# A change to a kernel

A Trainium2 kernel in raw Bass. Each change is traced through the code before it is run; then its result is given, and at the end why.

## The inputs

From the reference program:

~~~python
kernel_name = 'mk_xattn_ffn_d1_seqx_r8_fab4b9'
~~~

The reference program's inputs, by name, type and shape:

~~~text
x: float32 [32, 64, 512]
ctx_4096: float32 [32, 64, 512]
L0_ffn_gate_w: float32 [16, 512]
L0_ffn_w_gate_up: float32 [16, 256, 512]
L0_ffn_w_down: float32 [16, 512, 128]
L0_ffn_shared_w_gate_up: float32 [1024, 512]
L0_ffn_shared_w_down: float32 [512, 512]
~~~

## The kernel

This version passes the check below. Parts that the changes do not touch are left out, as marked.

~~~python
from contextlib import ExitStack
import numpy as np
import concourse.bass as bass
from concourse import mybir
F32 = mybir.dt.float32
F32R = mybir.dt.float32r
I32 = mybir.dt.int32
U32 = mybir.dt.uint32
ALU = mybir.AluOpType
ACT = mybir.ActivationFunctionType
AX = mybir.AxisListType
P = 128
SEQS, L, D = 32, 64, 512
TOKENS = SEQS * L
PAIRS = TOKENS // P
KB = D // P
TOPK = 8
SEGS = 2 * KB
E = 16
INTER = 128
SHARED = 512
SB = SHARED // P
CHOICES = 2
SLOT_TILES = (CHOICES * TOKENS + E * (P - 1)) // P
JW = SLOT_TILES + 1
RING = 4
EXPERT = KB * 2 * INTER + D
DOWN = KB * 2 * INTER
SLOT = 2 * EXPERT
ROWS_LOW, ROWS_HIGH = 4, 8
ROWS = ROWS_LOW + ROWS_HIGH
XG = 6
# ... lines 33 to 47 stand in the diff
    if context and odd:
        re[-1] -= re.sum(0)
# ... lines 50 to 91 stand in the diff
EARLY = 3 + 4 * P
# ... lines 93 to 103 stand in the diff
        "minus_one": np.full((P, 1), -1.0),
    }
    return np.concatenate([values[n].astype(np.float32) for n, _ in CONSTANTS], axis=1)
def build(nc, x, ctx, consts, gate, w_experts, sh_gu, sh_down, out):
    with ExitStack() as stack:
        def sb(name, shape, dt=F32):
            return stack.enter_context(nc.sbuf_tensor(name, shape, dt))
# ... lines 111 to 116 left out
        def sem(name):
            sems[name] = stack.enter_context(nc.semaphore(name))
            return sems[name]
        def wait(eng, s, value):
            if not (isinstance(value, int) and value <= 0):
                eng.wait_ge(s, value)
        def apart(eng, passed):
            eng.sem_inc(passed, 1)
# ... lines 125 to 128 left out
        at, C = 0, {}
        for name, width in CONSTANTS:
            C[name] = const_sb[:, at:at + width]
            at += width
        resid = sb("resid", [P, PAIRS * D])
        x2T_lo, = over([("x2T_lo", PAIRS * KB * P, F32R)])
        x2T = sb("x2T", [P, PAIRS * KB * P])
# ... lines 136 to 138 left out
        gate_sb = sb("gate_sb", [P, KB * E])
        xg_sb = sb("xg_sb", [P, 2 * D])
        silu_sb = sb("silu_sb", [P, D])
        RAW = KB * 2 * SHARED + SB * D
        shgu_sb, shd_sb, arena = over([("shgu_sb", KB * 2 * SHARED, F32), ("shd_sb", SB * D, F32), ("arena", 21 * D, F32)])
        _, sh_act, act_hi, act_lo, tokens_hi, spare, totals_cumul = over([
            ("shared_raw", RAW, F32), ("sh_act", SB * D, F32), ("act_hi", SB * D, F32R), ("act_lo", SB * D, F32R),
            ("tokens_hi", GT * D, F32R), ("spare", GT * D, F32), ("totals_cumul", D, F32)])
        _, rows_low = over([("rows_below", RAW + 2 * SB * D, F32), ("rows_low", ROWS_LOW * D, F32)])
# ... lines 148 to 151 left out
        def cut():
            b_at[0] += 1
            return arena[:, (b_at[0] - 1) * D:b_at[0] * D]
        ctx_halves = (xgT_hi[:, 0:D], xgT_lo[:, 0:D])
# ... lines 156 to 168 stand in the diff
        totals = totals_cumul[:, 0:E * PAIRS]
        cumul = totals_cumul[:, E * PAIRS:2 * E * PAIRS]
        assert SB * P == D and GT == SB
        def tile_of(tensor, p):
            return tensor[:, bass.ds(p * D, D)]
        def act_block(m):
            return sh_act.rearrange("p (t m n) -> p t m n", t=GT, m=SB)[:, :, m]
        raw = [where[:, 0:EXPERT] for where in (x2T, spare)]
        xg = [where[:, EXPERT:EXPERT + D] for where in (x2T, spare)] + [tile_of(x2T, t) for t in range(GT, 2 * GT)]
        assert EXPERT + D <= GT * D and len(xg) == XG
        y_out = [xg_sb[:, i * D:(i + 1) * D] for i in range(2)]
        xgT_halves = [[half[:, i * D:(i + 1) * D] for half in (xgT_hi, xgT_lo)] for i in range(2)]
# ... lines 181 to 194 left out
        y_in = [x2T[:, i * D:(i + 1) * D] for i in range(2 * GT)]
# ... lines 196 to 203 left out
        shift = [sb(f"shift{i}", [P, 1]) for i in range(2)]
        top_v = sb("top_v", [P, SEGS * TOPK])
# ... lines 206 to 211 stand in the diff
        r_idxf = sb("r_idxf", [P, CHOICES * PAIRS])
        r_exp = sb("r_exp", [P, PAIRS])
        r_sum = sb("r_sum", [P, PAIRS])
        r_w = sb("r_w", [P, CHOICES * PAIRS])
        chosen = [xg_sb[:, k * PAIRS * E:(k + 1) * PAIRS * E] for k in range(CHOICES)]
        chosen_any = xg_sb[:, 2 * PAIRS * E:3 * PAIRS * E]
        route_tmp = xg_sb[:, 3 * PAIRS * E:4 * PAIRS * E]
        e_before = sb("e_before", [P, E])
        e_count = sb("e_count", [P, E])
        e_tiles = sb("e_tiles", [P, E])
        e_cum = sb("e_cum", [P, E])
        e_start = sb("e_start", [P, E])
        pos_f = sb("pos_f", [P, CHOICES * PAIRS])
        pos_i = sb("pos_i", [P, CHOICES * PAIRS], I32)
        tile_e = sb("tile_e", [P, JW])
        tile_i, tile_slot = sb("tile_i", [P, JW], I32), sb("tile_slot", [P, JW], I32)
# ... lines 228 to 236 stand in the diff
        gate_loaded, shgu_loaded, shd_loaded = sem("gate_loaded"), sem("shgu_loaded"), sem("shd_loaded")
        x2_stored = [sem("x2_stored0"), sem("x2_stored1")]
# ... lines 239 to 241 left out
        root_ready = [sem("x_root_ready"), sem("resid_root_ready")]
        rstd_ready = [sem("x_rstd_ready"), sem("resid_rstd_ready")]
# ... lines 244 to 259 stand in the diff
        route_step, route_diff, route_exp = sem("route_step"), sem("route_diff"), sem("route_exp")
        chosen_ready, counts_psum = sem("chosen_ready"), sem("counts_psum")
# ... lines 262 to 283 left out
        dve_passed, pool_passed = sem("dve_passed"), sem("pool_passed")
# ... lines 285 to 296 left out
        def segs(ap):
            return ap.rearrange("p (s l) -> p s l", s=SEGS)
        def live(n, d):
            return n is None or 0 <= n + d < PAIRS
        def pair(h, b, d):
            return 2 * h + (b + d), (b + d) % 2
        def half(h, b, d):
            return h + (b + d) // 2
        def run(iteration):
            for n in range(-2, PAIRS + 3):
                iteration(n // 2, n % 2, n)
        block = stack.enter_context(nc.Block())
        @block.sync
# ... lines 310 to 316 stand in the diff
            def iteration(h, b, n):
                if live(n, 2) and n != -2:
                    load_pair(h + 1, b)
                if live(n, -2):
                    p, pb = pair(h, b, -2)
                    sp.wait_ge(x2n_ready, p + 1)
                    sp.dma_start(x2_rows[bass.ds(p * P, P), :], x2n[pb]).then_inc(x2_stored[pb], 16)
                if live(n, 0):
                    for j in range(n * SLOT_TILES // PAIRS, (n + 1) * SLOT_TILES // PAIRS):
                        sp.wait_ge(zeros_ready, 1)
                        sp.dma_start(x_slots[j * P:(j + 1) * P, :], tile_of(x2T, PAIRS - 1)).then_inc(slots_zeroed, 16)
                if n == 2:
                    sp.dma_start(shgu_sb[:, :], sh_gu[:, :]).then_inc(shgu_loaded, 16)
                    sp.dma_start(shd_sb[:, :], sh_down[:, :]).then_inc(shd_loaded, 16)
            sp.dma_start(tile_of(resid, 0), x[0:P, :]).then_inc(x_loaded[0], 16)
            sp.dma_start(const_sb[:, 0:EARLY], consts[:, 0:EARLY]).then_inc(early_loaded, 16)
            sp.dma_start(ctx_in[0], ctx[0:P, :]).then_inc(ctx_loaded[0], 16)
            sp.dma_start(const_sb[:, EARLY:], consts[:, EARLY:]).then_inc(const_loaded, 16)
            sp.dma_start(gate_sb[:, :], gate[:, :]).then_inc(gate_loaded, 16)
            run(iteration)
            for b in range(2):
                sp.wait_ge(x2_stored[b], 16 * PAIRS // 2)
# ... lines 339 to 348 left out
            def store_y(j):
                sp.wait_ge(y_ready, j + 1)
                sp.dma_start(y_rows[j * P:(j + 1) * P, :], y_out[j % 2]).then_inc(y_stored[j % 2], 16)
            all_scattered(sp)
            sp.wait_ge(sh_up_psum, 2 * SB)
# ... lines 354 to 358 left out
            with sp.Fori(0, PAIRS) as t:
                sp.wait_ge(y_added, t + 1)
                sp.wait_ge(sh_added, t + 1)
                sp.dma_start(out[bass.ds(t * P, P), :], tile_of(resid, t)).then_inc(out_stored, 16)
            sp.wait_ge(out_stored, 16 * PAIRS)
        @block.tensor
        def _(pe):
            mm = nc.tensor.matmul
            def split_product(ps, a, b, start, stop):
                terms = ((0, 0), (0, 1), (1, 0))
                for n, (i, k) in enumerate(terms):
                    last = mm(ps, a[i], b[k], start=start and n == 0, stop=stop and n == len(terms) - 1)
# ... lines 371 to 456 stand in the diff
            def shared_half(g, m, part, blocks=range(KB)):
                ps, done, read = ((ps_gate[m % 2], sh_gate_psum, sh_silu), (ps_up, sh_up_psum, sh_act_ready))[part]
                if 0 in blocks:
                    wait(pe, read, g * SB + m + part - 1)
                for c in blocks:
                    col = c * 2 * SHARED + part * SHARED + m * P
                    last = mm(ps[:, :].rearrange("p (t n) -> p t n", t=GT), shgu_sb[:, col:col + P], shared_tokens(g, c),
                              start=c == 0, stop=c == KB - 1)
                if KB - 1 in blocks:
                    last.then_inc(done, 1)
            def shared_down(g, t):
                if t == 0:
                    pe.wait_ge(sh_act_ready, (g + 1) * SB)
                for m in range(SB):
                    last = mm(ps_shared[t][:, :], sh_act[:, (t * SB + m) * P:(t * SB + m + 1) * P],
                              shd_sb[:, m * D:(m + 1) * D], start=m == 0, stop=m == SB - 1)
                last.then_inc(sh_out_psum, 1)
            def split_half(g, m, part):
# ... lines 475 to 478 left out
                first = part * SHARED + m * P
                for c in range(KB):
                    col = c * 2 * SHARED + first
                    last = split_product(ps[:, :].rearrange("p (t n) -> p t n", t=GT),
# ... lines 483 to 486 left out
            def split_down_part(g, t, m):
# ... lines 488 to 491 left out
                last = split_product(ps_shared[t][:, :],
# ... lines 493 to 526 left out
            def transposes(j):
                pe.wait_ge(xg_loaded[j % XG], 16 * (j // XG + 1))
                wait(pe, xgT_lo_ready, j - 1)
                for c in range(KB):
                    cols = slice(c * P, (c + 1) * P)
                    last = nc.tensor.transpose(ps_xgT[j % 2][:, cols], xg[j % XG][:, cols], C["identity"])
# ... lines 533 to 537 left out
            def gate_up(j, at):
                pe.wait_ge(xgT_lo_ready, j + 1)
                for c in range(KB):
                    last = split_product(ps_gu[j % 2][:, 0:2 * INTER],
# ... lines 542 to 547 left out
                nc.tensor.transpose(ps_actT[:, 0:P], act_sb[j % 2], C["identity"]).then_inc(actT_psum, 1)
# ... lines 549 to 555 left out
            at = [weights_at(0)]
# ... lines 557 to 591 left out
        def _(act):
            copy = nc.scalar.copy
            def shared_silu(g, m):
                n = g * SB + m
                act.wait_ge(sh_gate_psum, n + 1)
                wait(act, sh_act_ready, n)
                nc.scalar.activation(silu_sb[:, :], ps_gate[m % 2][:, :], ACT.Silu).then_inc(sh_silu, 1)
# ... lines 599 to 679 stand in the diff
                if n == PAIRS:
                    weights_hi(2, 5)
# ... lines 682 to 684 left out
            copy(matrices_halves[0], C["context"]).then_inc(matrices_hi_ready, 1)
            run(iteration)
            def down_weights_hi(m):
                copy(shd_hi[:, m * D:(m + 1) * D], shd_sb[:, m * D:(m + 1) * D]).then_inc(down_hi_ready, 1)
            def split_tokens_hi(g, tiles=range(GT)):
                for t in tiles:
                    wait(act, sh_up_psum, g * SB if g > 1 else 0)
                    copy(tokens_hi[:, t * D:(t + 1) * D], tile_of(x2T, g * GT + t)).then_inc(tokens_hi_ready, 1)
            def split_act_hi(g, m):
                wait(act, sh_out_psum, g * GT)
                act.wait_ge(sh_act_ready, g * SB + m + 1)
                copy(by_tile(act_halves[0][:, m * D:(m + 1) * D]), act_block(m)).then_inc(act_hi_ready, 1)
            def slots_hi(j):
                act.wait_ge(xgT_psum, j + 1)
                wait(act, gu_psum, j - 1)
                copy(xgT_halves[j % 2][0], ps_xgT[j % 2][:, :]).then_inc(xgT_hi_ready, 1)
# ... lines 701 to 759 left out
        def _(dve):
            tt, ts, stt = nc.vector.tensor_tensor, nc.vector.tensor_scalar, nc.vector.scalar_tensor_tensor
            def shared_multiply(g, m):
                dve.wait_ge(sh_silu, g * SB + m + 1)
                dve.wait_ge(sh_up_psum, g * SB + m + 1)
                tt(act_block(m), by_tile(ps_up[:, :]), by_tile(silu_sb[:, :]), ALU.mult).then_inc(sh_act_ready, 1)
            def moments(which, src, p):
                nc.vector.bn_stats(stats[which][:, :], src).then_inc(stats_done[which], 1)
# ... lines 768 to 790 stand in the diff
                    apart(dve, dve_passed)
# ... lines 792 to 840 stand in the diff
                    dve.wait_ge(ctx_hi_ready, 1)
                    tt(ctx_halves[1], ctx_in[0], ctx_halves[0].bitcast(F32), ALU.subtract).then_inc(ctx_lo_ready, 1)
            run(iteration)
# ... lines 844 to 849 left out
            def by_expert(ap):
                return ap.rearrange("p (t e) -> p t e", e=E)
# ... lines 852 to 855 left out
            dve.wait_ge(logits_ready, PAIRS)
            dve.wait_ge(x2T_kept, PAIRS)
            vals, idx = r_val[:, :].rearrange("p (t v) -> p t v", v=8), r_idx[:, :].rearrange("p (t v) -> p t v", v=8)
            log_t = by_expert(logits[:, :])
            for t in range(PAIRS):
                last = nc.vector.max(vals[:, t], log_t[:, t])
            then(last)
            for t in range(PAIRS):
                last = nc.vector.max_index(idx[:, t], vals[:, t], log_t[:, t])
# ... lines 865 to 869 left out
            for k in range(CHOICES):
                last = tt(by_expert(chosen[k]), over(C["count"][:, 0:E], dims, 1), over(idxf[:, k], dims, 2), ALU.is_equal)
# ... lines 872 to 925 left out
            def rest(dst, src, hi, done, hi_ready, value):
# ... lines 927 to 932 left out
            def split_act_lo(g, m):
                cols = slice(m * D, (m + 1) * D)
# ... lines 935 to 946 left out
            def down_weights_lo(m):
                cols = slice(m * D, (m + 1) * D)
# ... lines 949 to 1004 left out
        def _(pool):
            def root(which, p):
                tt = nc.gpsimd.tensor_tensor
                pool.wait_ge(meanvar_ready[which], p + 1)
                wait(pool, (xn_ready, x2n_ready)[which], p)
                tt(negmean[which][:, :], meanvar[which][:, 0:1], C["minus_one"], ALU.mult)
                tt(veps[which][:, :], meanvar[which][:, 1:2], C["eps"], ALU.add).then_inc(veps_ready[which], 1)
                pool.wait_ge(veps_ready[which], p + 1)
# ... lines 1013 to 1068 stand in the diff
            def load_raw(e):
                nc.gpsimd.dma_start(raw[e % 2], w_experts[:, e * EXPERT:(e + 1) * EXPERT]).then_inc(raw_loaded[e % 2], 16)
# ... lines 1071 to 1129 left out
~~~

## The check

Each version is built for the chip and then run in the instruction-level simulator with its race detector on. The run must end, and the outputs must be finite and agree with the reference within bounds. A version can fail by a data race, a semaphore race, a deadlock, NaN or inf, wrong values, a read of memory that it has not written, or a refusal by the build. The simulator fills memory that was never written with NaN and refuses most reads of bytes that still belong to an earlier tile. The race detector takes semaphore waits and drains, with what follows from them, as order. Queue order serves between TensorE's matmuls and transposes, except in the row-tile case below; on another engine it does not order a compute instruction's write after an earlier compute instruction's read, whatever the distance. It also counts as data races, when nothing orders them, two engines on one PSUM bank and 32-partition quadrant, reads included; two matmuls from different row tiles of one tiling mode into one bank and quadrant; and two Pool instructions in which different Q7 cores both read or both write the same 16 partitions, the cores being counted from each operand's start partition. A wait on an engine's compute instruction covers its earlier compute instructions. Most reads of SBUF or PSUM bytes last written under another tensor's name are refused, padding included.

## Change 1, to the kernel above

~~~diff
--- before.py
+++ after.py
@@ -33,15 +33,17 @@
 GROUPS = 4
 GT = PAIRS // GROUPS
 EPS = 1e-5
+EVEN = 96
+HALF = 64
 TAKEN = -3.0e38
 YTILES = 10
 YBUFS = YTILES * CHOICES
 SPLIT_FIRST = 2
-def spectrum_rows(seq, real):
-    return seq * 32 + np.arange(32) + (0 if real else 64)
+def angles(odd):
+    t, r = np.arange(L)[:, None], np.arange(32)[None, :]
+    return t, np.pi * (2 * r + odd) * t / L
 def forward(odd, context):
-    t, r = np.arange(L)[:, None], np.arange(32)[None, :]
-    angle = np.pi * (2 * r + odd) * t / L
+    t, angle = angles(odd)
     re, im = np.cos(angle), -np.sin(angle)
     if not odd:
         im[:, 0] = (-1.0) ** t[:, 0]
@@ -50,42 +52,33 @@
         im[-1] -= im.sum(0)
     if context and not odd:
         re[-1, 0] += L
-    out = np.zeros((P, P))
+    out = np.stack([re, re + im, re - im] if context else [re + im, re, im])
+    if not odd:
+        out[0, :, 0], out[1, :, 0], out[2, :, 0] = re[:, 0], im[:, 0], im[:, 0]
+    return out
+def inverse(odd, sign, scale):
+    t, angle = angles(odd)
+    re, im = 2 * np.cos(angle).T / L, 2 * np.sin(angle).T / L
+    out = np.stack([re - sign * im, sign * im, -re])
+    if not odd:
+        out[0, 0], out[1, 0], out[2, 0] = 1 / L, (-1.0) ** t[:, 0] / L, 0.0
+    return out * scale
+def mixed(context):
+    (e0, e1, e2), (o0, o1, o2) = forward(0, context), forward(1, context)
+    first, rest = np.concatenate([e0, e1, e2, o0], axis=1), np.zeros((P, P))
     for s in range(2):
-        out[s * L:(s + 1) * L, spectrum_rows(s, True)] = re
-        out[s * L:(s + 1) * L, spectrum_rows(s, False)] = im
-    return out
-def inverse_spectrum(odd, scale):
-    t, r = np.arange(L)[None, :], np.arange(32)[:, None]
-    angle = np.pi * (2 * r + odd) * t / L
-    out = np.zeros((P, P))
+        rest[s * L:(s + 1) * L, s * L:(s + 1) * L] = np.concatenate([o1, o2], axis=1)
+    return np.concatenate([first, first]), rest
+def unmixed():
+    (e0, e1, e2), (o0, o1, o2) = inverse(0, -1, 0.5), inverse(1, -1, 0.5)
+    rest = np.zeros((P, P))
     for s in range(2):
-        out[spectrum_rows(s, True), s * L:(s + 1) * L] = 2 * np.cos(angle) / L * scale
-        out[spectrum_rows(s, False), s * L:(s + 1) * L] = 2 * np.sin(angle) / L * scale
-    return out
-def inverse(odd, swapped, sign, scale):
-    t, r = np.arange(L)[None, :], np.arange(32)[:, None]
-    angle = np.pi * (2 * r + odd) * t / L
-    if swapped:
-        re = sign * 2 * np.sin(angle) / L
-        im = -re
-        if not odd:
-            re[0], im[0] = 0.0, 0.0
-    else:
-        re = 2 * np.cos(angle) / L
-        im = re.copy()
-        if not odd:
-            re[0], im[0] = 1 / L, (-1.0) ** t[0] / L
-    out = np.zeros((P, P))
-    for s in range(2):
-        out[spectrum_rows(s, True), s * L:(s + 1) * L] = re * scale
-        out[spectrum_rows(s, False), s * L:(s + 1) * L] = im * scale
-    return out
+        rest[s * L:(s + 1) * L, s * L:(s + 1) * L] = np.concatenate([o1, o2])
+    return np.concatenate([e0, e1, e2, o0]), rest
 CONSTANTS = [
     ("minus_half", 1), ("eps", 1), ("minus_one", 1),
-    ("even", P), ("odd", P), ("context", 2 * P),
-    ("corr_plain", P), ("corr_swapped", P),
-    ("out_even_plain", P), ("out_even_swapped", P), ("out_odd", P),
+    ("first", P), ("rest", P), ("context", 2 * P),
+    ("corr", L), ("out_first", L), ("out_rest", P),
     ("identity", P), ("earlier", P), ("ones", P), ("count", P), ("tile_edge", E),
     ("token", PAIRS),
 ]
@@ -93,11 +86,9 @@
 def constants():
     p = np.arange(P)
     values = {
-        "even": forward(0, False), "odd": forward(1, False),
-        "context": np.concatenate([forward(0, True), forward(1, True)], axis=1),
-        "corr_plain": inverse(0, False, 1, 1.0), "corr_swapped": inverse(0, True, 1, 1.0),
-        "out_even_plain": inverse(0, False, 1, 0.5), "out_even_swapped": inverse(0, True, -1, 0.5),
-        "out_odd": inverse_spectrum(1, 0.5),
+        "first": mixed(False)[0], "rest": mixed(False)[1], "context": np.concatenate(mixed(True), axis=1),
+        "corr": np.concatenate([inverse(0, 1, 1.0).reshape(96, L), np.zeros((32, L))]),
+        "out_first": unmixed()[0], "out_rest": unmixed()[1],
         "identity": np.eye(P), "earlier": np.triu(np.ones((P, P)), 1), "ones": np.ones((P, P)),
         "count": np.tile(p, (P, 1)), "tile_edge": np.tile(np.where(np.arange(E) > 0, P * np.arange(E), -1), (P, 1)),
         "token": p[:, None] + P * np.arange(PAIRS)[None, :], "minus_half": np.full((P, 1), -0.5), "eps": np.full((P, 1), EPS),
@@ -156,13 +147,12 @@
         matrices_halves = (xgT_hi[:, D:D + 2 * P], xgT_lo[:, D:D + 2 * P])
         ctx_in = [cut(), cut()]
         xn = silu_sb[:, :]
-        ctx_even, ctx_even_sw = [cut(), cut()], [cut(), cut()]
-        ctx_odd_re, ctx_odd_im = [cut(), cut()], [cut(), cut()]
-        prod_plain, prod_swapped = cut(), cut()
+        ctx_first = [[cut() for _ in range(2)] for _ in range(3)]
+        ctx_rest = [cut() for _ in range(3)]
+        products_in = [cut(), cut()]
         expz, lagw, lagwT = cut(), cut(), cut()
         out_prod = [cut(), cut()]
-        odd_prod = cut()
-        w_odd_sw = cut()
+        w_rest = cut()
         x2n = [cut(), cut()]
         x2T_tile = [xg_sb[:, 0:D], xg_sb[:, D:2 * D]]
         assert b_at[0] == 21
@@ -206,6 +196,7 @@
         top_e = sb("top_e", [P, SEGS * TOPK])
         top_s = sb("top_s", [P, SEGS])
         top_r = sb("top_r", [P, SEGS])
+        top_neg = sb("top_neg", [P, SEGS])
         logits = sb("logits", [P, PAIRS * E])
         r_val = sb("r_val", [P, PAIRS * 8])
         r_idx = sb("r_idx", [P, PAIRS * 8], U32)
@@ -228,9 +219,10 @@
         tile_need, tile_at = sb("tile_need", [P, JW], I32), sb("tile_at", [P, JW], I32)
         expert_free = sb("expert_free", [P, E], I32)
         bank = [stack.enter_context(nc.psum_tensor(f"bank{i}", [P, D], F32)) for i in range(8)]
-        ps_x, ps_even, ps_odd, ps_corr, ps_T, ps_w_even, ps_w_odd, ps_out = bank
+        ps_rest, ps_in0, ps_in1, ps_corr, ps_T, ps_w0, ps_w1, ps_out = bank
+        ps_in, ps_w = (ps_in0, ps_in1), (ps_w0, ps_w1)
         ps_xgT, ps_gu, ps_y, ps_actT = bank[1:3], bank[6:8], bank[3:5], bank[5]
-        ps_gate, ps_up, ps_shared = (bank[1], bank[7]), bank[2], (bank[0], bank[5], bank[3], bank[4])
+        ps_gate, ps_up, ps_shared = (bank[1], bank[6]), bank[2], (bank[0], bank[5], bank[3], bank[4])
         ps_rank, ps_total = bank[3], bank[4]
         early_loaded, const_loaded = sem("early_loaded"), sem("const_loaded")
         x_loaded, ctx_loaded = [sem("x_loaded0"), sem("x_loaded1")], [sem("ctx_loaded0"), sem("ctx_loaded1")]
@@ -244,16 +236,16 @@
         matrices_hi_ready, matrices_lo_ready = sem("matrices_hi_ready"), sem("matrices_lo_ready")
         ctx_hi_ready, ctx_lo_ready = sem("ctx_hi_ready"), sem("ctx_lo_ready")
         xn_ready, x_spectrum = sem("xn_ready"), sem("x_spectrum")
-        ctx_even_psum, ctx_even_ready = sem("ctx_even_psum"), sem("ctx_even_ready")
-        ctx_odd_psum, ctx_odd_ready = sem("ctx_odd_psum"), sem("ctx_odd_ready")
+        ctx_first_psum, ctx_first_ready = sem("ctx_first_psum"), sem("ctx_first_ready")
+        ctx_rest_psum, ctx_rest_ready = sem("ctx_rest_psum"), sem("ctx_rest_ready")
         products_ready, corr_psum = sem("products_ready"), sem("corr_psum")
-        maxima_ready, centered, lags_marked = sem("maxima_ready"), sem("centered"), sem("lags_marked")
+        maxima_ready, top_neg_ready, top_diff_ready = sem("maxima_ready"), sem("top_neg_ready"), sem("top_diff_ready")
+        lags_marked, top_exp_ready = sem("lags_marked"), sem("top_exp_ready")
         exp_ready, top_sum_ready, masked = sem("exp_ready"), sem("top_sum_ready"), sem("masked")
         top_r_ready = sem("top_r_ready")
         lagw_ready, lagwT_psum, lagwT_ready = sem("lagw_ready"), sem("lagwT_psum"), sem("lagwT_ready")
-        w_even_psum, w_odd_psum = sem("w_even_psum"), sem("w_odd_psum")
-        w_odd_sw_ready, odd_im_products = sem("w_odd_sw_ready"), sem("odd_im_products")
-        odd_product_ready = sem("odd_product_ready")
+        w_first_psum, w_rest_psum, w_rest_ready = sem("w_first_psum"), sem("w_rest_psum"), sem("w_rest_ready")
+        out_rest_ready = sem("out_rest_ready")
         out_products_ready, out_psum, resid_ready = sem("out_products_ready"), sem("out_psum"), sem("resid_ready")
         x2n_ready, x2T_psum, x2T_ready, x2T_kept = sem("x2n_ready"), sem("x2T_psum"), sem("x2T_ready"), sem("x2T_kept")
         logits_psum, logits_ready = sem("logits_psum"), sem("logits_ready")
@@ -310,7 +302,7 @@
         def _(sp):
             def load_pair(h, b):
                 p = 2 * h + b
-                wait(sp, ctx_odd_psum, p - 1)
+                wait(sp, ctx_rest_psum, p - 1)
                 wait(sp, stats_done[0], p - 1)
                 sp.dma_start(tile_of(resid, p), x[bass.ds(p * P, P), :]).then_inc(x_loaded[b], 16)
                 sp.dma_start(ctx_in[b], ctx[bass.ds(p * P, P), :]).then_inc(ctx_loaded[b], 16)
@@ -371,86 +363,89 @@
                 return last
             def of_halves(halves, pick):
                 return tuple(pick(half) for half in halves)
-            def output(p):
-                wait(pe, resid_ready, p)
-                pe.wait_ge(out_products_ready, 2 * p + 1)
-                mm(ps_out[:, :], C["out_even_plain"], out_prod[0], start=True, stop=False)
-                mm(ps_out[:, :], C["out_even_swapped"], out_prod[1], start=False, stop=False)
-                pe.wait_ge(odd_product_ready, p + 1)
-                mm(ps_out[:, :], C["out_odd"], odd_prod, start=False, stop=True).then_inc(out_psum, 1)
+            def each_sequence(psums, w, data, width):
+                for s in range(2):
+                    rows = slice(s * HALF, (s + 1) * HALF)
+                    last = mm(psums[s][0:width, :], w[rows, 0:width], data[rows, :], start=True, stop=True)
+                return last
             def iteration(h, b, n):
                 if n == 0:
                     pe.wait_ge(const_loaded, 16)
                     pe.wait_ge(gate_loaded, 16)
                 if live(n, 0):
-                    p, _ = pair(h, b, 0)
-                    pe.wait_ge(products_ready, p + 1)
-                    wait(pe, lags_marked, p)
+                    pe.wait_ge(products_ready, n + 1)
+                    wait(pe, masked, n)
                     for c in range(KB):
-                        cols = slice(c * P, (c + 1) * P)
-                        mm(ps_corr[:, cols], prod_plain[:, cols], C["corr_plain"], start=True, stop=False)
-                        last = mm(ps_corr[:, cols], prod_swapped[:, cols], C["corr_swapped"], start=False, stop=True)
+                        for s in range(2):
+                            at = c * P + s * L
+                            last = mm(ps_corr[:, at:at + L], products_in[s][0:EVEN, c * P:(c + 1) * P], C["corr"][0:EVEN, :],
+                                      start=True, stop=True)
                     last.then_inc(corr_psum, 1)
                 if n == PAIRS:
                     shared_half(0, 0, 0, range(2, KB))
                 if live(n, -1):
-                    p, _ = pair(h, b, -1)
-                    pe.wait_ge(lagw_ready, p + 1)
-                    wait(pe, x2T_ready, p - 1)
+                    pe.wait_ge(lagw_ready, n)
+                    wait(pe, x2T_ready, n - 2)
                     for c in range(KB):
                         cols = slice(c * P, (c + 1) * P)
                         last = nc.tensor.transpose(ps_T[:, cols], lagw[:, cols], C["identity"])
                     last.then_inc(lagwT_psum, 1)
-                if n == PAIRS:
-                    output(PAIRS - 2)
+                if n == PAIRS + 1:
+                    shared_half(0, 0, 1, range(2, KB))
+                    shared_half(0, 1, 0, range(2))
                 if n == PAIRS + 2:
                     shared_half(0, 1, 0, range(2, 3))
-                if live(n, -3):
-                    p, pb = pair(h, b, -3)
-                    pe.wait_ge(x2T_ready, p + 1)
-                    for c in range(KB):
-                        last = mm(ps_w_even[:, 0:E], x2T_tile[pb][:, c * P:(c + 1) * P], gate_sb[:, c * E:(c + 1) * E],
-                                  start=c == 0, stop=c == KB - 1)
-                    last.then_inc(logits_psum, 1)
-                if n == PAIRS + 1:
-                    shared_half(0, 0, 1, range(2, KB))
-                    pe.wait_ge(resid_ready, PAIRS)
-                    shared_half(0, 1, 0, range(2))
-                if live(n, -1):
-                    p, _ = pair(h, b, -1)
-                    pe.wait_ge(lagwT_ready, p + 1)
-                    mm(ps_w_odd[:, :], C["odd"], lagwT, start=True, stop=True).then_inc(w_odd_psum, 1)
-                    wait(pe, logits_ready, p - 1)
-                    mm(ps_w_even[:, :], C["even"], lagwT, start=True, stop=True).then_inc(w_even_psum, 1)
                 if live(n, 1):
-                    p, pb = pair(h, b, 1)
-                    pe.wait_ge(ctx_lo_ready, p + 1)
-                    wait(pe, ctx_even_ready, p)
-                    split_product(ps_even[:, :], of_halves(matrices_halves, lambda w: w[:, 0:P]), ctx_halves,
-                                  True, True).then_inc(ctx_even_psum, 1)
-                    pe.wait_ge(xn_ready, p + 1)
-                    wait(pe, products_ready, p)
-                    mm(ps_x[:, :], C["even"], xn, start=True, stop=True).then_inc(x_spectrum, 1)
-                    wait(pe, ctx_odd_ready, p)
-                    split_product(ps_odd[:, :], of_halves(matrices_halves, lambda w: w[:, P:2 * P]), ctx_halves,
-                                  True, True).then_inc(ctx_odd_psum, 1)
+                    pe.wait_ge(ctx_lo_ready, n + 2)
+                    terms = ((0, 0), (0, 1), (1, 0))
+                    for k, (i, j) in enumerate(terms):
+                        for s in range(2):
+                            rows = slice(s * HALF, (s + 1) * HALF)
+                            last = mm(ps_in[s][:, :], matrices_halves[i][rows, 0:P], ctx_halves[j][rows, :],
+                                      start=k == 0, stop=k == len(terms) - 1)
+                    last.then_inc(ctx_first_psum, 1)
                 if n == PAIRS - 1:
                     pe.wait_ge(shgu_loaded, 16)
                     pe.wait_ge(x2T_kept, GT)
-                    pe.wait_ge(ctx_even_ready, PAIRS)
-                    pe.wait_ge(ctx_odd_ready, PAIRS)
                     shared_half(0, 0, 0, range(2))
+                if live(n, -1):
+                    pe.wait_ge(lagwT_ready, n)
+                    wait(pe, out_products_ready, n - 1)
+                    each_sequence(ps_w, C["first"], lagwT, P).then_inc(w_first_psum, 1)
+                    wait(pe, ctx_rest_ready, min(n + 1, PAIRS))
+                    mm(ps_rest[:, :], C["rest"], lagwT, start=True, stop=True).then_inc(w_rest_psum, 1)
+                if live(n, -3):
+                    pb = (n - 3) % 2
+                    pe.wait_ge(x2T_ready, n - 2)
+                    wait(pe, resid_ready, min(n - 1, PAIRS))
+                    for c in range(KB):
+                        last = mm(ps_out[:, 0:E], x2T_tile[pb][:, c * P:(c + 1) * P], gate_sb[:, c * E:(c + 1) * E],
+                                  start=c == 0, stop=c == KB - 1)
+                    last.then_inc(logits_psum, 1)
+                if live(n, 1):
+                    pe.wait_ge(xn_ready, n + 2)
+                    pe.wait_ge(ctx_first_ready, n + 2)
+                    each_sequence(ps_in, C["first"], xn, EVEN).then_inc(x_spectrum, 1)
+                    wait(pe, w_rest_ready, n)
+                    split_product(ps_rest[:, :], of_halves(matrices_halves, lambda w: w[:, P:2 * P]), ctx_halves,
+                                  True, True).then_inc(ctx_rest_psum, 1)
                 if n == PAIRS:
                     shared_half(0, 0, 1, range(2))
+                if live(n, -1):
+                    wait(pe, resid_ready, n - 1)
+                    wait(pe, logits_ready, n - 2)
+                    pe.wait_ge(out_products_ready, n)
+                    for s in range(2):
+                        mm(ps_out[s * HALF:(s + 1) * HALF, :], C["out_first"], out_prod[s], start=True, stop=False, skip_group_check=True)
+                    pe.wait_ge(out_rest_ready, n)
+                    mm(ps_out[:, :], C["out_rest"], w_rest, start=False, stop=True, skip_group_check=True).then_inc(out_psum, 1)
                 if live(n, -2):
-                    p, pb = pair(h, b, -2)
-                    pe.wait_ge(x2n_ready, p + 1)
+                    pe.wait_ge(x2n_ready, n - 1)
+                    wait(pe, lagwT_ready, min(n, PAIRS))
                     for c in range(KB):
                         cols = slice(c * P, (c + 1) * P)
-                        last = nc.tensor.transpose(ps_T[:, cols], x2n[pb][:, cols], C["identity"])
+                        last = nc.tensor.transpose(ps_T[:, cols], x2n[n % 2][:, cols], C["identity"])
                     last.then_inc(x2T_psum, 1)
-                if live(n, -1) and n != PAIRS - 1:
-                    output(pair(h, b, -1)[0])
             def shared_tokens(g, c, where=x2T):
                 cols = where[:, bass.ds(g * GT * D, GT * D)]
                 return cols.rearrange("p (t c n) -> p c t n", t=GT, c=KB)[:, c]
@@ -599,81 +594,60 @@
             def normalise(which, dst, src, p, done):
                 act.wait_ge(rstd_ready[which], p + 1)
                 nc.scalar.activation(dst, src, ACT.Identity, bias=shift[which][:, :], scale=rstd[which][:, :]).then_inc(done, 1)
-            def even_context(h, b, n):
-                if live(n, 1):
-                    p, pb = pair(h, b, 1)
-                    act.wait_ge(ctx_even_psum, p + 1)
-                    wait(act, out_products_ready, 2 * (p - 1) - 1)
-                    copy(ctx_even[pb], ps_even[:, :])
-                    copy(ctx_even_sw[pb][0:64, :], ps_even[64:128, :])
-                    copy(ctx_even_sw[pb][64:128, :], ps_even[0:64, :]).then_inc(ctx_even_ready, 1)
             def weights_hi(first, last):
                 for part, m in WEIGHT_BLOCKS[first:last]:
                     copy(weight_block(shgu_hi, part, m), weight_block(shgu_sb, part, m)).then_inc(weights_hi_ready, 1)
-            def ahead(h, b, n):
-                if live(n, 2):
-                    p, pb = pair(h, b, 2)
-                    act.wait_ge(ctx_loaded[pb], 16 * (half(h, b, 2) + 1))
-                    wait(act, ctx_odd_psum, p)
-                    copy(ctx_halves[0], ctx_in[pb]).then_inc(ctx_hi_ready, 1)
-                if live(n, 2):
-                    p, _ = pair(h, b, 2)
-                    wait(act, x_spectrum, p)
-                    normalise(0, xn, tile_of(resid, p), p, xn_ready)
             def iteration(h, b, n):
-                if live(n, -1):
-                    p, _ = pair(h, b, -1)
-                    act.wait_ge(lagwT_psum, p + 1)
-                    wait(act, w_even_psum, p)
-                    copy(lagwT, ps_T[:, :]).then_inc(lagwT_ready, 1)
+                if live(n, -3):
+                    act.wait_ge(x2T_psum, n - 2)
+                    wait(act, x2T_kept, n - 4)
+                    wait(act, logits_psum, n - 4)
+                    copy(x2T_tile[(n - 3) % 2], ps_T[:, :]).then_inc(x2T_ready, 1)
                 if n == PAIRS + 2:
                     act.wait_ge(x2T_ready, PAIRS)
                     act.wait_ge(slots_zeroed, 16 * SLOT_TILES)
                     copy(tile_of(x2T, PAIRS - 1), x2T_tile[(PAIRS - 1) % 2]).then_inc(x2T_kept, 1)
-                if live(n, -3):
-                    p, _ = pair(h, b, -3)
-                    act.wait_ge(logits_psum, p + 1)
-                    copy(logits[:, bass.ds(p * E, E)], ps_w_even[:, 0:E]).then_inc(logits_ready, 1)
+                if live(n, -1):
+                    act.wait_ge(lagwT_psum, n)
+                    wait(act, w_rest_psum, n - 1)
+                    copy(lagwT, ps_T[:, :]).then_inc(lagwT_ready, 1)
+                if live(n, 1):
+                    act.wait_ge(ctx_first_psum, n + 2)
+                    wait(act, out_products_ready, n - 1)
+                    copy(ctx_first[(n + 1) % 3][0], ps_in[0][:, :])
+                    copy(ctx_first[(n + 1) % 3][1], ps_in[1][:, :]).then_inc(ctx_first_ready, 1)
                 if n == PAIRS + 1:
                     shared_silu(0, 0)
-                if n == 0:
-                    even_context(h, b, n)
                 if live(n, 0):
-                    p, _ = pair(h, b, 0)
-                    act.wait_ge(centered, p + 1)
-                    nc.scalar.activation(top_e[:, :], top_e[:, :], ACT.Exp)
-                    nc.scalar.activation(expz, expz, ACT.Exp).then_inc(exp_ready, 1)
+                    act.wait_ge(top_neg_ready, n + 1)
+                    lags = segs(ps_corr[:, :])
+                    for s in range(SEGS):
+                        last = nc.scalar.activation(segs(expz)[:, s], lags[:, s], ACT.Exp, bias=top_neg[:, s:s + 1], scale=1.0)
+                    last.then_inc(exp_ready, 1)
+                    act.wait_ge(top_diff_ready, n + 1)
+                    nc.scalar.activation(top_e[:, :], top_e[:, :], ACT.Exp).then_inc(top_exp_ready, 1)
                 if live(n, -1):
-                    p, _ = pair(h, b, -1)
-                    act.wait_ge(w_odd_psum, p + 1)
-                    wait(act, odd_product_ready, p)
-                    copy(w_odd_sw[0:64, :], ps_w_odd[64:128, :])
-                    nc.scalar.mul(w_odd_sw[64:128, :], ps_w_odd[0:64, :], -1.0).then_inc(w_odd_sw_ready, 1)
+                    act.wait_ge(w_rest_psum, n)
+                    wait(act, out_psum, n - 1)
+                    copy(w_rest, ps_rest[:, :]).then_inc(w_rest_ready, 1)
+                if live(n, -3):
+                    act.wait_ge(logits_psum, n - 2)
+                    copy(logits[:, (n - 3) * E:(n - 2) * E], ps_out[:, 0:E]).then_inc(logits_ready, 1)
                 if live(n, -2):
-                    p, pb = pair(h, b, -2)
-                    wait(act, x2T_psum, p - 1)
-                    wait(act, x2_stored[pb], 16 * half(h, b, -2))
-                    normalise(1, x2n[pb], tile_of(resid, p), p, x2n_ready)
-                if n != 0:
-                    even_context(h, b, n)
-                if live(n, -2):
-                    p, pb = pair(h, b, -2)
-                    act.wait_ge(x2T_psum, p + 1)
-                    wait(act, x2T_kept, p - 1)
-                    wait(act, logits_psum, p - 1)
-                    copy(x2T_tile[pb], ps_T[:, :]).then_inc(x2T_ready, 1)
-                if n == -1:
-                    ahead(h, b, n)
+                    wait(act, x2T_psum, n - 3)
+                    wait(act, x2_stored[n % 2], 16 * ((n - 2) // 2))
+                    normalise(1, x2n[n % 2], tile_of(resid, n - 2), n - 2, x2n_ready)
                 if live(n, 1):
-                    p, pb = pair(h, b, 1)
-                    act.wait_ge(ctx_odd_psum, p + 1)
-                    wait(act, odd_product_ready, p - 1)
-                    copy(ctx_odd_re[pb][0:64, :], ps_odd[0:64, :])
-                    copy(ctx_odd_re[pb][64:128, :], ps_odd[0:64, :])
-                    copy(ctx_odd_im[pb][0:64, :], ps_odd[64:128, :])
-                    copy(ctx_odd_im[pb][64:128, :], ps_odd[64:128, :]).then_inc(ctx_odd_ready, 1)
-                if n != -1:
-                    ahead(h, b, n)
+                    act.wait_ge(ctx_rest_psum, n + 2)
+                    wait(act, out_rest_ready, n - 1)
+                    copy(ctx_rest[(n + 1) % 3], ps_rest[:, :]).then_inc(ctx_rest_ready, 1)
+                if live(n, 2):
+                    p = n + 2
+                    act.wait_ge(ctx_loaded[p % 2], 16 * (p // 2 + 1))
+                    wait(act, ctx_rest_psum, p)
+                    copy(ctx_halves[0], ctx_in[p % 2]).then_inc(ctx_hi_ready, 1)
+                    wait(act, x_spectrum, p)
+                    normalise(0, xn, tile_of(resid, p), p, xn_ready)
                 if n == PAIRS - 1:
                     act.wait_ge(shgu_loaded, 16)
                     weights_hi(0, 2)
@@ -768,23 +742,9 @@
                 dve.wait_ge(stats_done[which], p + 1)
                 apart(dve, dve_passed)
                 nc.vector.bn_aggr(meanvar[which][:, :], stats[which][:, :]).then_inc(meanvar_ready[which], 1)
-            def products(h, b, n):
-                if live(n, 1):
-                    p, pb = pair(h, b, 1)
-                    dve.wait_ge(x_spectrum, p + 1)
-                    dve.wait_ge(ctx_even_ready, p + 1)
-                    tt(prod_plain, ps_x[:, :], ctx_even[pb], ALU.mult)
-                    tt(prod_swapped, ps_x[:, :], ctx_even_sw[pb], ALU.mult).then_inc(products_ready, 1)
-            def moments_ahead(h, b, n):
-                if live(n, 2):
-                    p, pb = pair(h, b, 2)
-                    wait(dve, xn_ready, p)
-                    dve.wait_ge(x_loaded[pb], 16 * (half(h, b, 2) + 1))
-                    apart(dve, dve_passed)
-                    moments(0, tile_of(resid, p), p)
             def iteration(h, b, n):
                 if live(n, -2):
-                    p, pb = pair(h, b, -2)
+                    p = n - 2
                     dve.wait_ge(out_psum, p + 1)
                     tt(tile_of(resid, p), ps_out[:, :], tile_of(resid, p), ALU.add).then_inc(resid_ready, 1)
                     dve.wait_ge(resid_ready, p + 1)
@@ -792,49 +752,43 @@
                     moments(1, tile_of(resid, p), p)
                 if n == PAIRS + 1:
                     shared_multiply(0, 0)
+                lags, tops = segs(ps_corr[:, :]), segs(top_v[:, :])
                 if live(n, 0):
-                    p, _ = pair(h, b, 0)
-                    dve.wait_ge(corr_psum, p + 1)
+                    dve.wait_ge(corr_psum, n + 1)
                     apart(dve, dve_passed)
-                    lags, tops = segs(ps_corr[:, :]), segs(top_v[:, :])
                     for s in range(SEGS):
                         last = nc.vector.max(tops[:, s], lags[:, s])
                     last.then_inc(maxima_ready, 1)
-                    dve.wait_ge(maxima_ready, p + 1)
-                    largest = tops[:, :, 0:1]
-                    tt(segs(top_e[:, :]), tops, largest.to_broadcast([P, SEGS, TOPK]), ALU.subtract)
-                    tt(segs(expz), lags, largest.to_broadcast([P, SEGS, L]), ALU.subtract).then_inc(centered, 1)
-                    wait(dve, lagwT_psum, p)
+                if live(n, 2):
+                    p = n + 2
+                    wait(dve, xn_ready, p)
+                    dve.wait_ge(x_loaded[p % 2], 16 * (p // 2 + 1))
+                    apart(dve, dve_passed)
+                    moments(0, tile_of(resid, p), p)
+                if live(n, -1):
+                    p = n - 1
+                    dve.wait_ge(w_first_psum, p + 1)
+                    tt(out_prod[0], ps_w[0][:, :], ctx_first[p % 3][0], ALU.mult)
+                    tt(out_prod[1], ps_w[1][:, :], ctx_first[p % 3][1], ALU.mult).then_inc(out_products_ready, 1)
+                if live(n, 0):
+                    dve.wait_ge(maxima_ready, n + 1)
+                    dve.wait_ge(exp_ready, n + 1)
                     apart(dve, dve_passed)
                     for s in range(SEGS):
-                        last = nc.vector.match_replace(segs(lagw)[:, s], tops[:, s], lags[:, s], TAKEN)
+                        last = nc.vector.match_replace(lags[:, s], tops[:, s], lags[:, s], TAKEN)
                     last.then_inc(lags_marked, 1)
-                if live(n, -1):
-                    p, pb = pair(h, b, -1)
-                    dve.wait_ge(w_even_psum, p + 1)
-                    tt(out_prod[0], ps_w_even[:, :], ctx_even[pb], ALU.mult)
-                    tt(out_prod[1], ps_w_even[:, :], ctx_even_sw[pb], ALU.mult).then_inc(out_products_ready, 1)
-                if n == 0:
-                    products(h, b, n)
-                if live(n, 0):
-                    p, _ = pair(h, b, 0)
-                    dve.wait_ge(exp_ready, p + 1)
+                    dve.wait_ge(top_exp_ready, n + 1)
                     nc.vector.reduce_sum(top_s[:, :], segs(top_e[:, :]), axis=AX.X).then_inc(top_sum_ready, 1)
-                    dve.wait_ge(lags_marked, p + 1)
-                    stt(lagw, lagw, TAKEN, expz, ALU.is_equal, ALU.mult).then_inc(masked, 1)
-                    dve.wait_ge(top_sum_ready, p + 1)
+                    wait(dve, lagwT_psum, n)
+                    dve.wait_ge(lags_marked, n + 1)
+                    stt(lagw, ps_corr[:, :], TAKEN, expz, ALU.is_equal, ALU.mult).then_inc(masked, 1)
+                    dve.wait_ge(top_sum_ready, n + 1)
                     nc.vector.reciprocal(top_r[:, :], top_s[:, :]).then_inc(top_r_ready, 1)
-                if live(n, -1):
-                    p, pb = pair(h, b, -1)
-                    dve.wait_ge(w_odd_sw_ready, p + 1)
-                    dve.wait_ge(ctx_odd_ready, p + 1)
-                    tt(odd_prod, ps_w_odd[:, :], ctx_odd_re[pb], ALU.mult).then_inc(out_products_ready, 1)
-                if n == -1:
-                    moments_ahead(h, b, n)
-                if n != 0:
-                    products(h, b, n)
-                if n != -1:
-                    moments_ahead(h, b, n)
+                if live(n, 1):
+                    dve.wait_ge(x_spectrum, n + 2)
+                    for s in range(2):
+                        last = tt(products_in[s][0:EVEN, :], ps_in[s][0:EVEN, :], ctx_first[(n + 1) % 3][s][0:EVEN, :], ALU.mult)
+                    last.then_inc(products_ready, 1)
                 if n == -2:
                     dve.wait_ge(matrices_hi_ready, 1)
                     tt(matrices_halves[1], C["context"], matrices_halves[0].bitcast(F32), ALU.subtract).then_inc(matrices_lo_ready, 1)
@@ -1013,56 +967,44 @@
                 tt(rstd[which][:, :], veps[which][:, :], C["minus_half"], ALU.pow).then_inc(root_ready[which], 1)
                 pool.wait_ge(root_ready[which], p + 1)
                 tt(shift[which][:, :], negmean[which][:, :], rstd[which][:, :], ALU.mult).then_inc(rstd_ready[which], 1)
-            def keep(h, b, n):
-                if live(n, -3) and n != PAIRS + 2:
-                    p, pb = pair(h, b, -3)
-                    pool.wait_ge(x2T_ready, p + 1)
-                    nc.gpsimd.tensor_copy(tile_of(x2T, p), x2T_tile[pb]).then_inc(x2T_kept, 1)
             def rest(dst, src, hi, done, hi_ready, value):
                 pool.wait_ge(hi_ready, value)
                 nc.gpsimd.tensor_tensor(dst, src, hi.bitcast(F32), ALU.subtract).then_inc(done, 1)
             def weights_lo(first, last):
                 for i, (part, m) in list(enumerate(WEIGHT_BLOCKS))[first:last]:
                     rest(*(weight_block(w, part, m) for w in (shgu_lo, shgu_sb, shgu_hi)), weights_lo_ready, weights_hi_ready, i + 1)
-            def odd_product(h, b, n):
+            def iteration(h, b, n):
+                tt = nc.gpsimd.tensor_tensor
+                if live(n, -2):
+                    root(1, n - 2)
+                if live(n, 0):
+                    pool.wait_ge(maxima_ready, n + 1)
+                    tops = segs(top_v[:, :])
+                    tt(top_neg[:, :].unsqueeze(2), tops[:, :, 0:1], C["minus_one"].unsqueeze(1).to_broadcast([P, SEGS, 1]), ALU.mult).then_inc(top_neg_ready, 1)
+                    tt(segs(top_e[:, :]), tops, tops[:, :, 0:1].to_broadcast([P, SEGS, TOPK]), ALU.subtract).then_inc(top_diff_ready, 1)
+                if live(n, 2):
+                    root(0, n + 2)
+                if live(n, -3) and n != PAIRS + 2:
+                    pool.wait_ge(x2T_ready, n - 2)
+                    nc.gpsimd.tensor_copy(tile_of(x2T, n - 3), x2T_tile[(n - 3) % 2]).then_inc(x2T_kept, 1)
                 if live(n, -1):
-                    p, pb = pair(h, b, -1)
-                    pool.wait_ge(w_odd_sw_ready, p + 1)
-                    nc.gpsimd.tensor_tensor(w_odd_sw, w_odd_sw, ctx_odd_im[pb], ALU.mult).then_inc(odd_im_products, 1)
-                    pool.wait_ge(out_products_ready, 2 * p + 2)
-                    pool.wait_ge(odd_im_products, p + 1)
-                    nc.gpsimd.tensor_tensor(odd_prod, odd_prod, w_odd_sw, ALU.add).then_inc(odd_product_ready, 1)
-            def iteration(h, b, n):
-                if live(n, -2):
-                    p, _ = pair(h, b, -2)
-                    root(1, p)
-                if n == PAIRS:
-                    odd_product(h, b, n)
-                    keep(h, b, n)
-                else:
-                    keep(h, b, n)
-                    if n != PAIRS - 1:
-                        odd_product(h, b, n)
+                    pool.wait_ge(w_rest_ready, n)
+                    tt(w_rest, w_rest, ctx_rest[(n - 1) % 3], ALU.mult).then_inc(out_rest_ready, 1)
                 if live(n, 0):
-                    p, _ = pair(h, b, 0)
-                    pool.wait_ge(masked, p + 1)
-                    pool.wait_ge(top_r_ready, p + 1)
+                    pool.wait_ge(masked, n + 1)
+                    pool.wait_ge(top_r_ready, n + 1)
                     w = segs(lagw)
-                    nc.gpsimd.tensor_tensor(w, w, top_r[:, :].unsqueeze(2).to_broadcast([P, SEGS, L]),
-                                            ALU.mult).then_inc(lagw_ready, 1)
+                    tt(w, w, top_r[:, :].unsqueeze(2).to_broadcast([P, SEGS, L]), ALU.mult).then_inc(lagw_ready, 1)
+                if live(n, 2) and n != -2:
+                    p = n + 2
+                    pool.wait_ge(ctx_hi_ready, p + 1)
+                    tt(ctx_halves[1], ctx_in[p % 2], ctx_halves[0].bitcast(F32), ALU.subtract).then_inc(ctx_lo_ready, 1)
                 if n == PAIRS - 1:
-                    odd_product(h, b, n)
                     weights_lo(0, 2)
                 if n == PAIRS:
                     weights_lo(2, 5)
                 if n == PAIRS + 1:
                     weights_lo(5, 8)
-                if live(n, 2):
-                    p, pb = pair(h, b, 2)
-                    root(0, p)
-                    if n != -2:
-                        pool.wait_ge(ctx_hi_ready, p + 1)
-                        nc.gpsimd.tensor_tensor(ctx_halves[1], ctx_in[pb], ctx_halves[0].bitcast(F32), ALU.subtract).then_inc(ctx_lo_ready, 1)
             nc.gpsimd.memset(tile_of(x2T, PAIRS - 1), 0.0).then_inc(zeros_ready, 1)
             pool.wait_ge(early_loaded, 16)
             run(iteration)
~~~

### Trace

1. Hunks in order.
- Host: three-product complex multiplication; new `first`, `rest`, `corr`, `out_first`, `out_rest`, `context`.
- Arena: `ctx_first` 3×2, `ctx_rest` 3, `products_in` 2, `w_rest`. New `top_neg`.
- Banks: 0 `ps_rest`, 1/2 `ps_in`, 3 `ps_corr`, 4 `ps_T`, 5/6 `ps_w`, 7 `ps_out`; `ps_gate` is 1 and 6.
- Semaphores renamed and added; the load waits on `ctx_rest_psum`.
- TensorE: row tiles of 64, output column halves, new order.
- ScalarE: new copies, exp straight from PSUM. VectorE: in-place `match_replace`. Pool: `top_neg`, `top_e`, `w_rest`, later `ctx_lo`.

2. Is the algebra right? With x=(a,b) and context=(c,d), the products are (a+b)c, a(c+d), b(c−d). P0−P2=ac+bd and P0−P1=bc−ad, the product with the conjugate. `inverse(...,1,...)` gives P0(cos−sin)+P1 sin−P2 cos, as required. Sign −1 flips the imaginary part, as the old swapped output matrix did. For even r=0, DC is in plane 0 and Nyquist in planes 1 and 2; the inverse uses 1/L, alternating 1/L and 0, so Nyquist counts once. Four planes of 32 rows make 128; `corr` is 96+32 rows by 64. The odd planes o1, o2 are block diagonal for both input and output. The values agree.

3. Layout: 2+6+3+2+3+2+1+2=21 cuts, matching `b_at[0] == 21`. `EARLY`=3+4P still ends after `context`. The spectrum constants shrink from nine P to six P, so 32 bytes of `top_neg` cost nothing net.

4. Are the matmuls legal? K=64 operands start at partition 0 or 64 on both sides. s=0 writes bank 1 or 5, s=1 bank 2 or 6, so the two row tiles never share a bank. `corr` uses K=96 from partition 0. Output halves start at partitions 0 and 64 with K=128, which are column tiles. The PSUM page of the Trainium skill says `first_mm` clears only the bank's written quadrants, so the second half does not clear the first. `out_rest` with `start=False` then adds on all four quadrants. The increment on the s=1 matmul covers s=0, since matmuls complete in program order.

5. `ps_in`, trip n=0: `corr` waits `products_ready` 1, then context 1 overwrites the banks. ScalarE's `ctx_first_ready` 2 precedes `each_sequence`, and VectorE reads after `x_spectrum` 2. At n=-1 nothing earlier exists. At n=8, `products_ready` 9 covers tile 8 before context 9 is written. No reader is left behind.

6. `ps_rest`: could context 1 at n=0 overwrite context 0 before ScalarE reads it? `wait(pe, w_rest_ready, 0)` vanishes and the `w_rest` section is not live. But `ctx_first_ready` 2 comes from ScalarE trip 0, after `ctx_rest` 0 in trip -1, so that wait covers it. At n=8, `ctx_rest_ready` 9 precedes W 7, and `w_rest_ready` 8 precedes context 9. At n=16, `min` gives 16.

7. `ps_T` and `ps_out`. At n=8, lagw 7 transposes after `x2T_ready` 6 (tile 5); x2n 6 transposes after `lagwT_ready` 8. At n=17 `min` gives 16. Logits 5 waits `resid_ready` 7 (tile 6 read); output 7 waits `logits_ready` 6. At n=18 logits 15 waits `resid_ready` 16. Each write follows its reader.

8. `ps_corr`: VectorE max, `maxima_ready`, Pool `top_neg`, ScalarE exp, `exp_ready`, then `match_replace`. No ScalarE read meets a VectorE access in bank 3. In-place fp32 is an allowed PSUM write. `lags_marked` precedes the masked read, and the next `corr` waits `masked`. The masking operation has one PSUM and one SBUF tensor input.

9. Small buffers. Is `top_s` overwritten while trip n-1's reciprocal reads it, now that the `lagwT_psum` wait stands later? `corr_psum` n+1 follows `products_ready` n+1, issued on VectorE after that reciprocal, and completion covers it. `top_r` is written after `lagwT_psum` n, which follows Pool's `lagw_ready`. `top_v` is released by `top_exp_ready` and `lags_marked`, `top_e` by `top_exp_ready`. `expz` is rewritten after `top_neg_ready` n+1, which follows the new max and so `masked` n. `top_neg` is released the same way.

10. Rings of three: at n=8 ScalarE writes `ctx_first[0]` for tile 9; its last user, tile 6, is covered by `out_products_ready` 7. `ctx_rest[0]` has `out_rest_ready` 7. Pool reads `ctx_rest` tile 7 after `w_rest_ready` 8, after ScalarE wrote it. `out_prod` is released by `out_psum` n-1; `w_rest` by the same count; `products_in` by `corr_psum` n+1. `ctx_halves[1]` is rewritten after `ctx_hi_ready`, which follows `ctx_rest_psum`. `meanvar[1]` is rewritten after `out_psum`, which depends on Pool's `out_rest_ready` issued after the older `root(1)`.

11. Deadlock at n=8? TensorE `corr` and lagw use trip 7 work. Context 9 uses Pool's last operation of trip 7, fed by ScalarE trip 7. `lagwT` is ScalarE's second step and needs only the transpose. `ctx_first` then needs context 9, already issued before TensorE waits for `lagwT`. Exp needs max and Pool `top_neg`, behind `root(1,6)` from output 6. VectorE's `moments(0)` uses `xn_ready` 10 from trip 7, then W 7. The `w_rest` copy needs exp and W, both available before context-rest 9. Logits copy, products and Pool multiply feed output 7; x2n follows. The load needs `ctx_rest_psum` 9 from trip 7. No edge points back.

12. Tail banks. At n=15 `shared_half` opens bank 1 after `products_ready` 16, and no spectrum work follows. At n=16 bank 2 is free by the same wait. At n=17 bank 6 is free: TensorE waited `out_products_ready` 16 at n=16. Bank 7 holds logits 15 until ScalarE's copy; the printed `shared_half` calls do not use it. The remaining order around `gate_up` is left out.

13. Tail SBUF. `sh_act` takes arena cuts 0–3, if `over` stacks from one base (its body is left out). `ctx_first[0]` is read for tile 15 by VectorE at n=16; before `shared_multiply` at n=17, `out_psum` 16 follows `out_products_ready` 16. Cuts 12–15 under `tokens_hi` are `products_in[1]`, `expz`, `lagw`, `lagwT`; ScalarE has passed `logits_psum` 16, behind all their readers.

14. `ctx_lo_ready` has VectorE's first increment, then Pool's. Pool's second follows `ctx_hi_ready` 2, behind `ctx_rest_psum` 1 and TensorE's wait for count 1, so the increments are ordered. `x2T_kept` keeps fifteen Pool increments and one from ScalarE.

15. Weighing: no fault follows from the printed lines. The riskiest new access is context 1 into `ps_rest` at n=0, closed by `pe.wait_ge(ctx_first_ready, n + 2)`. Residual risk lies in left-out tail lines using banks 6 and 7, and in small-tile fp32 rules. The forecast is a pass.

Verdict before the run: it passes the check (chance of passing: 81 in 100).

### Result

The version passed the check. It also gave the right result on a Trainium2 chip.

## Why change 1 passed

A near version failed with a data race:

~~~text
PsumBankConflict: PSUM bank conflict (core 0): DVE READ(bank3) and the earlier Activation READ(bank3) both use PSUM bank 3, partitions 0-31, and nothing orders them: the earlier instruction is Activation instruction #18 and engine DVE is only synchronized with Activation instructions through #14.
Prior Instruction I-6386 : ACT Activation out=[dt.float32@arena_set+7104:[[10752, 128], [1, 64]]] in=[dt.float32@bank3_set+448:[[512, 128], [1, 64]], dt.float32@top_neg_set+7:[[8, 128], [1, 1]], 1, 0] func=ActivationFunctionType.Exp  update:S[exp_ready]++1
[cut]
~~~

From that version to this one:

~~~diff
--- before.py
+++ after.py
@@ -624,6 +624,5 @@
                     for s in range(SEGS):
                         last = nc.scalar.activation(segs(expz)[:, s], lags[:, s], ACT.Exp, bias=top_neg[:, s:s + 1], scale=1.0)
-                        if s % (SEGS // 2) == SEGS // 2 - 1:
-                            last.then_inc(exp_ready, 1)
+                    last.then_inc(exp_ready, 1)
                     act.wait_ge(top_diff_ready, n + 1)
                     nc.scalar.activation(top_e[:, :], top_e[:, :], ACT.Exp).then_inc(top_exp_ready, 1)
@@ -774,8 +773,7 @@
                 if live(n, 0):
                     dve.wait_ge(maxima_ready, n + 1)
+                    dve.wait_ge(exp_ready, n + 1)
+                    apart(dve, dve_passed)
                     for s in range(SEGS):
-                        if s % (SEGS // 2) == 0:
-                            dve.wait_ge(exp_ready, 2 * n + 1 + s // (SEGS // 2))
-                            apart(dve, dve_passed)
                         last = nc.vector.match_replace(lags[:, s], tops[:, s], lags[:, s], TAKEN)
                     last.then_inc(lags_marked, 1)
~~~

Bank 3 (`ps_corr`) could most easily have broken. ScalarE now runs eight exps straight from it, and VectorE rewrites it in place with `match_replace`. The order holds because `last.then_inc(exp_ready, 1)` sits after the segment loop, and VectorE does `dve.wait_ge(exp_ready, n + 1)` before its first segment. A wait on the eighth exp covers the seven before it.

The near version incremented `exp_ready` after segments 3 and 7, and VectorE waited `2 * n + 1` before segments 0 to 3. The message names I-6386, reading `bank3_set+448` with `top_neg_set+7`: segment 7, ScalarE #18. VectorE was synchronized only through #14, four exps earlier, which is segment 3. The VectorE instruction is not named; it is likely a first-half `match_replace`. On that reading the columns are disjoint, but the bank and partitions 0-31 are shared.

The deciding rule is bank × quadrant, reads included. It comes from the check and the message, and the PSUM page of the Trainium skill reports the same collision on hardware.

The other end also holds: ScalarE starts only after `top_neg_ready`, which follows `maxima_ready` on the last `max`, and the next `corr` matmul waits `masked`.

The trace in hindsight. The forecast was right. Step 8 decided it: it follows max, `top_neg`, exp, `exp_ready`, `match_replace` and finds no ScalarE read of bank 3 beside a VectorE access. It does not say that the single increment on the last exp carries this, and step 15 ranks `ps_rest` as riskier.

Step 11 is false in "needs only the transpose": the copy also has `wait(act, w_rest_psum, n - 1)`, count 7 at n=8, met by the previous trip's W 6, so no cycle follows. It is also false that lagw uses only trip 7 work: its transpose has `wait(pe, x2T_ready, n - 2)`, count 6, which is ScalarE's first step of trip 8. That step needs only work of earlier trips, so again no cycle follows.

Step 9 is false for `top_e`: Pool never waits on `top_exp_ready`, and the last reader is VectorE's `reduce_sum`. What releases the buffer is `pool.wait_ge(maxima_ready, n + 1)`, because the new `max` is issued on VectorE after that `reduce_sum`.

Step 13 rested on the left-out body of `over`, and step 12 left the order around `gate_up` open. The pass shows no fault there in the simulator, and the chip run gave the right result.

To carry over. When one engine's per-segment PSUM reads are handed to another engine, check that the wait covers the last segment in that bank and quadrant; releasing disjoint columns by halves still collides, even read against read.
